# A change to a kernel

A Trainium2 kernel in raw Bass. Each change is traced through the code before it is run; then its result is given, and at the end why.

## The inputs

From the reference program:

~~~python
kernel_name = 'mk_decoder_preln_d1_seqx_r8_9d40ed'
~~~

The reference program's inputs, by name, type and shape:

~~~text
x: float32 [4, 512, 128]
ctx_1024: float32 [4, 77, 128]
L0_attn_w_norm_in: float32 [128]
L0_attn_conv_w: float32 [128, 4]
L0_attn_conv_b: float32 [128]
L0_attn_wq: float32 [128, 512]
L0_attn_wk: float32 [128, 512]
L0_attn_wv: float32 [128, 1024]
L0_attn_w_out: float32 [1024, 128]
L0_attn_w_spike: float32 [128, 512]
L0_attn_w_au: float32 [128, 64]
L0_attn_b_au: float32 [64]
L0_attn_w_ad: float32 [64, 512]
L0_attn_b_ad: float32 [512]
L0_attn_alpha_spike: float32 [1, 8, 64]
L0_attn_w_beta: float32 [128, 8]
L0_attn_b_beta: float32 [8]
L0_attn_beta_spike: float32 [1, 8, 64]
L0_attn_w_hn: float32 [8, 128]
L0_attn_w_u1: float32 [128, 64]
L0_attn_b_u1: float32 [64]
L0_attn_w_u2: float32 [64, 128]
L0_attn_b_u2: float32 [128]
L0_attn_w_ffn: float32 [128]
L0_attn_w_ff1: float32 [128, 512]
L0_attn_w_ff3: float32 [128, 512]
L0_attn_w_ff2: float32 [512, 128]
L0_xattn_Wq: float32 [128, 1024]
L0_xattn_bq: float32 [1024]
L0_xattn_Wk: float32 [128, 1024]
L0_xattn_bk: float32 [1024]
L0_xattn_Wv: float32 [128, 1024]
L0_xattn_bv: float32 [1024]
L0_xattn_Wo: float32 [1024, 128]
L0_xattn_bo: float32 [128]
L0_xattn_ln_gamma: float32 [128]
L0_xattn_ln_beta: float32 [128]
L0_ffn_k0: bool [256, 512]
L0_ffn_k1: bool [512, 512]
L0_ffn_k2: bool [512, 128]
L0_ffn_s0: float32 []
L0_ffn_s1: float32 []
L0_ffn_s2: float32 []
~~~

## The kernel

This version passes the check below. Parts that the changes do not touch are left out, as marked.

~~~python
from contextlib import ExitStack
import concourse.bass as bass
from concourse import mybir
P = 128
F32 = mybir.dt.float32
U32 = mybir.dt.uint32
U8 = mybir.dt.uint8
ACT = mybir.ActivationFunctionType
ALU = mybir.AluOpType
AX = mybir.AxisListType
VEC = {}
_at = 0
# ... lines 13 to 19 left out
def decoder_kernel(nc, x, ctx_in, vec_in, wq, wk, w_spike, wv, w_out, w_au, w_ad, w_beta, w_u1, w_u2,
                   w_ff1, w_ff3, w_ff2, Wq, Wk, Wv, Wo, k0, k1, k2, out):
    B, T, D = x.shape
    TOK = B * T
    NT = TOK // P
    DK, DV = 64, 128
# ... lines 26 to 28 left out
    LEVELS = 6
    R = w_au.shape[1]
    FT = w_ff1.shape[1] // P
    XP = Wq.shape[1] // P
    XH = 2 * XP
    S = ctx_in.shape[1]
    CTX = B * S
    assert D == P and 2 * DK == P and DV == P and T == 512 and HP == 4 and XP == 8
    ctx = ExitStack()
    with ctx:
        def sb(name, shape, dt=F32):
            return ctx.enter_context(nc.sbuf_tensor(name, shape, dt))
        def sem(name):
            return ctx.enter_context(nc.semaphore(name))
        banks = ctx.enter_context(nc.psum_tensor("banks", [P, 8 * 512], F32))
        bank = [banks[:, 512 * i:512 * i + 512] for i in range(8)]
# ... lines 45 to 61 left out
        def region(shape, of=work, cursor=used):
            n = 1
            for s in shape:
                n *= s
            flat = of[:, cursor[0]:cursor[0] + n]
            cursor[0] += n
            assert cursor[0] <= of.shape[1], cursor
            names = "abcd"[:len(shape)]
            if len(shape) == 1:
                return flat
            sizes = {c: s for c, s in zip(names[1:], shape[1:])}
            return flat.rearrange(f"p ({' '.join(names)}) -> p {' '.join(names)}", **sizes)
# ... lines 74 to 77 left out
        wbeta_rep = region([HP, 2, DK])
# ... lines 79 to 85 left out
        ROWS = P // GROUPS
# ... lines 87 to 105 left out
        rr, bh, bz, r2 = [region([NT]) for _ in range(4)]
# ... lines 107 to 115 left out
        assert NROW * DK == LEVELS * P
# ... lines 117 to 127 left out
        def by_batch(ps):
            return ps.rearrange("p (b t) -> p b t", b=B)
# ... lines 130 to 166 left out
        group_rows = [slice(ROWS * g, ROWS * g + ROWS) for g in range(GROUPS)]
        used[0] = 0
        wout_sb = region([2 * HP, D])
        ctx_sb = region([B, D])[0:S]
        rows_start = used[0]
        assert rows_start <= HP * P + HP * 2 * DK + HP * P
# ... lines 173 to 179 left out
        EA = spare_region([3, LEVELS + 1, HP, C])
# ... lines 181 to 190 left out
        tot_two = [[None] + [region([HP, C >> l]) for l in range(1, LEVELS)] for _ in range(2)]
# ... lines 192 to 253 left out
        head_rows = [slice(C * par, C * par + C) for par in range(2)]
# ... lines 255 to 258 left out
        def packed(ps, l):
            return ps[:, 0:HP * W].rearrange("p (a j t) -> p a j t", a=HP, t=1 << l)
# ... lines 261 to 263 left out
        crossed = [(par, 2 * ((par + swap) % 2) + s) for s in range(2) for swap in range(2) for par in range(2)]
        def from_head(par, hp):
            return head_rows[par], hp
        def to_time(par, hp):
            return head_rows[hp // 2], 2 * par + hp % 2
        class Round:
            def __init__(self, it):
                c = it // B
                self.it, self.b = it, it % B
                self.tok = slice(self.b * T + c * C, self.b * T + c * C + C)
                self.c = c
                self.two, self.three, self.four = it % 2, it % 3, it % 4
                self.chunk = slice(self.b * C, self.b * C + C)
# ... lines 277 to 295 left out
        with nc.Block() as block:
            @block.sync
            def _(sp):
# ... lines 299 to 314 left out
            def _(gp):
# ... lines 316 to 337 left out
                def scales(first, n, done):
                    cols = slice(first * B, (first + n) * B)
# ... lines 340 to 372 left out
                for par in range(2):
                    gp.tensor_copy(pick[:, ROWS + par:ROWS + par + 1], bdones[:, C * par:C * par + 1]).then_inc(pick_ok, 1)
# ... lines 375 to 380 left out
                for slot in range(3):
                    gp.tensor_copy(EA[:, slot, 0], eye.unsqueeze(1).broadcast_to([P, HP, C])).then_inc(zeroed, 1)
# ... lines 383 to 426 left out
            def _(ve):
# ... lines 428 to 468 left out
                def prefix(n, l):
                    ve.wait_ge(lvl_mm, n.it * LEVELS + l + 1)
                    ve.wait_ge(kq_ok, n.it * NKQ + l + 1)
                    if l == 0:
                        second = KQ[:, n.four].rearrange("p x a (j s) -> p x a j s", s=2)[:, :, :, :, 1]
                        by = aT[:, :, n.tok].rearrange("p a (j s) -> p a j s", s=2)[:, :, :, 0].unsqueeze(1)\
                            .broadcast_to([P, 2, HP, W])
                    else:
                        second = KQ[:, n.four].rearrange("p x a (j s t) -> p x a j s t", s=2, t=1 << l)[:, :, :, :, 1]
                        by = tot_two[n.two][l].rearrange("p a (j s) -> p a j s", s=2)[:, :, :, 0:1].unsqueeze(1)\
                            .broadcast_to([P, 2, HP, W >> l, 1 << l])
                        ve.wait_ge(tot_ok, n.it * NTOT + l)
                    ve.tensor_tensor(second, second, by, ALU.mult).then_inc(kq_ok, 1)
                def suffix(n, l):
# ... lines 483 to 487 left out
                    else:
                        by = tot_two[n.two][l].rearrange("p a (j s) -> p a j s", s=2)[:, :, :, 1:2]\
                            .broadcast_to([P, HP, W >> l, 1 << l])
                        ve.wait_ge(ks_ok, n.it * NKS + l)
                    ve.tensor_tensor(first, first, by, ALU.mult).then_inc(ks_ok, 1)
                def diagonal(n):
# ... lines 494 to 496 left out
                    ve.tensor_tensor(EA[:, n.three, LEVELS], diag_out, eye.unsqueeze(1).broadcast_to([P, HP, C]), ALU.mult)\
                        .then_inc(aq_ok, 1)
                    ve.wait_ge(aq_ok, n.it + 1)
                def keep(n, l):
                    late = late_mask[:, l].rearrange("p (j t) -> p j t", t=1 << l).bitcast(U32).unsqueeze(1).unsqueeze(1)\
                        .broadcast_to([P, 2, HP, W >> l, 1 << l])
                    pair = EA[:, n.three].rearrange("p e a t -> p e (a t)")[:, l:LEVELS + 1:LEVELS - l]
                    kept = pair.rearrange("p x (a j s t) -> p x a j s t", a=HP, s=2, t=1 << l)[:, :, :, :, 1]
# ... lines 505 to 515 left out
                def update(n, half):
                    ve.wait_ge(s_dec, n.it + 1)
                    ve.wait_ge(s_mm, n.it + 1)
                    heads = slice(2 * half, 2 * half + 2)
                    ve.tensor_tensor(state[:, n.b, heads, :], state[:, n.b, heads, :], value_out[:, heads], ALU.add)\
# ... lines 521 to 606 left out
                ve.tensor_copy(wbeta_rep, wbeta_sb.rearrange("p (a b) -> p a b", b=2).unsqueeze(3)
                               .broadcast_to([P, HP, 2, DK])).then_inc(gate_w, 1)
# ... lines 609 to 673 left out
            def _(pe):
# ... lines 675 to 724 left out
                def sum_squares(k, h):
# ... lines 726 to 731 left out
                    at = ROWS - norm_row(k, h)
                    for g, rows in enumerate(group_rows):
                        last = pe.matmul(bank[SS_BANK][rows, :], pick[:, at:at + ROWS], sq_buf[:, GROUPS * h + g, :],
                                         start=k <= 1 and h == 0, stop=k in (0, NPAIR - 1) and h == 1, skip_group_check=True)
                    last.then_inc(ss_mm, 1)
                def spread_norm(k, h):
# ... lines 738 to 746 left out
                    at = DK * norm_row(k, h)
                    for g, rows in enumerate(group_rows):
                        last = pe.matmul(bank[spread_bank(k, g)][:, :], spread[rows, at:at + 2 * DK],
# ... lines 750 to 825 left out
                def values(n):
                    pe.wait_ge(s_ok, n.it * 2)
                    pe.wait_ge(ksn_ok, min(n.it + 2, ROUNDS))
                    for par in range(2):
                        for half, to in enumerate(head_rows):
                            pe.matmul(value_out[to, 2 * par:2 * par + 2], hT[:, n.tok],
                                      wv_sb[:, 2 * half:2 * half + 2, par, :], start=True, stop=False,
# ... lines 833 to 848 left out
                def read_state(n, swap):
# ... lines 850 to 854 left out
                    for s in range(2):
                        for par in range(2):
                            hp = 2 * ((par + swap) % 2) + s
                            (rows, hp), (to, a) = from_head(par, hp), to_time(par, hp)
# ... lines 859 to 996 left out
            def _(ac):
                def square_rows(k):
                    ac.wait_ge(mean_ok, k + 1)
                    for b in range(B):
                        col = slice(k * B + b, k * B + b + 1)
                        last = ac.activation(hn(k)[:, b], of_pair(xn, k)[:, b], ACT.Square, bias=neg_mean[:, col],
                                             accum_out=square_sum[:, col])
# ... lines 1004 to 1009 left out
                def stairs():
                    ac.wait_ge(folded, NFOLD)
                    for g, rows in enumerate(group_rows):
                        last = ac.copy(spread[rows].rearrange("p (r d) -> p r d", d=DK),
                                       ident[rows, ROWS * g:ROWS * g + NROW].unsqueeze(2).broadcast_to([ROWS, NROW, DK]))
                    last.then_inc(spread_ok, 1)
                def normal(k):
                    ac.wait_ge(std_ok, 2 if k == 0 else 4)
                    for b in range(B):
                        col = slice(k * B + b, k * B + b + 1)
                        last = ac.activation(hn(k)[:, b], of_pair(xn, k)[:, b], ACT.Identity, bias=bh[:, col], scale=rr[:, col])
                    last.then_inc(hn_ok, 1)
                def centred(k):
                    ac.wait_ge(std_ok, 2 if k == 0 else 4)
                    for b in range(B):
                        col = slice(k * B + b, k * B + b + 1)
                        last = ac.activation(zn(k)[:, b], of_pair(xn, k)[:, b], ACT.Identity, bias=bz[:, col],
                                             scale=inv_std[:, col])
# ... lines 1028 to 1119 left out
                def keep_out(n):
                    ac.wait_ge(yout_mm, n.it + 1)
                    for par, dst in enumerate((qT, kT)):
                        ac.copy(dst[:, :, n.tok].rearrange("p (x s) t -> p s x t", s=2),
                                turned[:, 2 * par:2 * par + 2].rearrange("p s (x t) -> p s x t", x=2))\
# ... lines 1125 to 1179 left out
                soft_conv(2)
                keep_qk(4, 2)
                keep_h0(3)
                soft_conv(3)
                soft_au(2)
                keep_qk(6, 2)
                soft_au(3)
                norm_root(0)
                centred(0)
                centred(1)
                keep_z(0)
                centred(2)
                keep_z(1)
                centred(3)
                keep_z(2)
                keep_z(3)
                keep_qk(8, 4)
                soft_alpha(first[0])
                keep_qk(12, 1)
                soft_beta(first[0])
                keep_qk(13, 2)
                soft_alpha(first[1])
                keep_qk(15, 1)
                soft_beta(first[1])
                keep_qk(16, 2)
                soft_alpha(first[2])
                keep_qk(18, 2)
                soft_beta(first[2])
                keep_qk(20, 3)
                soft_alpha(first[3])
                keep_qk(23, 9)
                norm_root(1)
                for n in range(HP, NSD):
                    keep_drive(n)
                rounds(body)
        late = gates[:, :, :, :].rearrange("p g a t -> p (g a t)")
        late_at, used[0] = [0], rows_start
        def late_region(shape):
            return region(shape, late, late_at)
        wff1_sb = late_region([FT * P])
        wff3_sb = late_region([FT * P])
        wff2_sb = late_region([FT, D])
        Wq_sb = late_region([XP, P])
        Wk_sb = late_region([XP, P])
        Wv_sb = late_region([XP * P])
        Wo_sb = late_region([XP, D])
        N0 = k0.shape[1]
        F2 = N0 // P
        w0_sb = late_region([2, N0])
        w1_sb = late_region([F2, k1.shape[1]])
        w2_sb = late_region([F2, D])
        k0_sb = late_region([2 * N0 // 4]).bitcast(U8).rearrange("p (a n) -> p a n", a=2)
        k1_sb = late_region([F2 * k1.shape[1] // 4]).bitcast(U8).rearrange("p (a n) -> p a n", a=F2)
        k2_sb = late_region([F2 * D // 4]).bitcast(U8).rearrange("p (a n) -> p a n", a=F2)
        NTB = T // P
        Q2 = late_region([XP, T])
# ... lines 1236 to 1242 stand in the diff
        FH = hT[:, :].rearrange("p (f t) -> p f t", f=FT)
        smx = region([2, 3, XH])
        sq, cen, gate, y1, n0, x1, n1 = [region([T]) for _ in range(7)]
        y_t = region([T])
        sga, sgb, x2, n3 = [late_region([T]) for _ in range(4)]
        ao, n2 = sgb, sga
        u1_gate, u1_act = FH[0:R, 0], FH[0:R, 1]
        x_nat = region([T // P, D])
        s0x2 = region([1])
        s1x2 = region([1])
# ... lines 1253 to 1259 stand in the diff
            return qT[:, :, row(b)]
        def H2(b):
            return kT[:, :, row(b)]
# ... lines 1263 to 1269 stand in the diff
        n_rs, n_bc, n_out, cen_out = sem("n_rs"), sem("n_bc"), sem("n_out"), sem("cen_out")
        ff_mm, ff_sig, ff_mul, ff_ok = sem("ff_mm"), sem("ff_sig"), sem("ff_mul"), sem("ff_ok")
        ff2_mm, x1_ok, x_in = sem("ff2_mm"), sem("x1_ok"), sem("x_in")
        q2_mm, q2_ok = sem("q2_mm"), sem("q2_ok")
        cb_ok, kb_mm, kb_ok, vb_mm, vb_ok = sem("cb_ok"), sem("kb_mm"), sem("kb_ok"), sem("vb_mm"), sem("vb_ok")
        sc_mm, mx_ok, sub_done, exp_ok = sem("sc_mm"), sem("mx_ok"), sem("sub_done"), sem("exp_ok")
        turn_mm, turned_a, turned_v = sem("turn_mm"), sem("turned_a"), sem("turned_v")
        weigh_mm, xo_done, xo_late = sem("weigh_mm"), sem("xo_done"), sem("xo_late")
        row_out, kept = sem("row_out"), sem("kept")
        sum_ok, inv_ok, pr_ok = sem("sum_ok"), sem("inv_ok"), sem("pr_ok")
        wo_mm, wo_ok, x2_ok = sem("wo_mm"), sem("wo_ok"), sem("x2_ok")
        h1_mm, h1_ok, h2_mm, h2_ok = sem("h1_mm"), sem("h1_ok"), sem("h2_mm"), sem("h2_ok")
        h3_mm, y_ok, yt2_mm = sem("h3_mm"), sem("y_ok"), sem("yt2_mm")
        NORMS = 4
        CEN = 3
        TW_FF, TW_Q, TW_K, TW_V, TW_O, TW_SIGN = (16 * n for n in (3, 4, 5, 6, 7, 10))
        with nc.Block() as block:
            @block.sync
            def _(sp):
                for dst, src in ((wff1_sb, w_ff1), (wff3_sb, w_ff3),
                                 (wff2_sb, w_ff2.rearrange("(a p) d -> p a d", p=P)),
                                 (Wq_sb, Wq.rearrange("d (a n) -> d a n", a=XP)),
                                 (Wk_sb, Wk.rearrange("d (a n) -> d a n", a=XP)), (Wv_sb, Wv),
                                 (Wo_sb, Wo.rearrange("(a p) d -> p a d", p=P)),
                                 (k0_sb, k0.rearrange("(a p) n -> p a n", p=P)),
                                 (k1_sb, k1.rearrange("(a p) n -> p a n", p=P)),
                                 (k2_sb, k2.rearrange("(a p) n -> p a n", p=P))):
                    sp.dma_start(dst, src).then_inc(tw, 16)
                out_v = out.rearrange("b t d -> (b t) d").rearrange("(b n p) d -> b p n d", p=P, n=NTB)
                x_v = x.rearrange("b t d -> (b t) d").rearrange("(b n p) d -> b p n d", p=P, n=NTB)
                sp.dma_start(x_nat, x_v[0]).then_inc(x_in, 16)
                def store(b):
                    sp.wait_ge(row_out, b + 1)
                    sp.dma_start(out_v[b], y_t.rearrange("p (n d) -> p n d", n=NTB)).then_inc(kept, 16)
                for b in range(B):
                    if b + 1 < B:
                        sp.wait_ge(x1_ok, b + 1)
                        sp.dma_start(x_nat, x_v[b + 1]).then_inc(x_in, 16)
                    if b:
                        store(b - 1)
                store(B - 1)
# ... lines 1311 to 1317 stand in the diff
                gp.tensor_scalar(w2_sb, k2_sb, 2.0, -1.0, ALU.mult, ALU.add).then_inc(signs, 1)
                gp.wait_ge(signs, 3)
                gp.tensor_tensor(w0_sb[:, 0], w0_sb[:, 0], w0_sb[:, 1], ALU.subtract).then_inc(signs, 1)
                gp.tensor_scalar(s0x2, v("s0"), 2.0, None, ALU.mult).then_inc(signs, 1)
                gp.tensor_scalar(s1x2, v("s1"), 2.0, None, ALU.mult).then_inc(signs, 1)
                gp.tensor_tensor(centre_w, ident[:, :], mean_w[:, :], ALU.subtract).then_inc(signs, 1)
                def root(b, k):
                    gp.wait_ge(n_eps, b * NORMS + k + 1)
                    gp.tensor_tensor(stat[:, 1], stat[:, 0], half[:, 0:NTB], ALU.pow).then_inc(n_rs, 1)
                def normalise(b, n):
                    gp.wait_ge(inv_ok, b * NTB + n + 1)
                    gp.tensor_tensor(PR[:, n % 2], PR[:, n % 2],
                                     smx[:, n % 2, 2, :].unsqueeze(2).broadcast_to([P, XH, S]), ALU.mult)\
                        .then_inc(pr_ok, 1)
                for b in range(B):
                    root(b, 0)
                    root(b, 1)
                    for n in range(NTB):
                        normalise(b, n)
                    root(b, 2)
                    root(b, 3)
            @block.tensor
            def _(pe):
                def turn_context():
                    pe.wait_ge(ctx_ld, 16)
                    for j in range(B):
                        last = pe.transpose(bank[0][:, j * S:(j + 1) * S], ctx_sb[:, j, :], ident[0:S, 0:S])
                    last.then_inc(ctx_mm, 1)
                def centre(src):
                    pe.matmul(bank[2][:, :], centre_w, src, start=True, stop=True).then_inc(n_cen, 1)
                def mean_square(b, k):
                    pe.wait_ge(n_sq, b * NORMS + k + 1)
                    for n in range(NTB):
                        last = pe.matmul(bank[3][:, n:n + 1], sq[:, n * P:(n + 1) * P], mean_w[:, 0:1],
                                         start=True, stop=True)
                    last.then_inc(n_mm, 1)
                def spread_root(b, k):
                    pe.wait_ge(n_rs, b * NORMS + k + 1)
                    for n in range(NTB):
                        last = pe.matmul(bank[3][:, n * P:(n + 1) * P], stat[:, 1, n:n + 1].broadcast_to([P, P]),
                                         ident[:, :], start=True, stop=True)
                    last.then_inc(n_bc, 1)
                def front_u1(b):
                    if b:
                        pe.wait_ge(sub_done, b * 3 * NTB)
                    pe.matmul(bank[5][0:R, :], wu1_sb[:, :], zT[:, row(b)], start=True, stop=True).then_inc(u1_mm, 1)
                def front_out(b, heads):
                    for h in heads:
                        last = pe.matmul(bank[4][:, :], wout_sb[:, h, :], (qT, kT)[h % 2][:, h // 2, row(b)],
                                         start=h == 0, stop=h == 2 * HP - 1)
                        if h == 2 * HP - 1:
                            last.then_inc(at_mm, 1)
                def front_u2(b):
                    pe.wait_ge(u1_ok, b + 1)
                    pe.matmul(bank[5][:, :], wu2_sb[:, :], u1_act, start=True, stop=True).then_inc(u2_mm, 1)
                def connect_first(b):
# ... lines 1374 to 1378 left out
                def connect_second(b, f, ps, parts):
# ... lines 1380 to 1382 left out
                    for a in parts:
                        last = pe.matmul(ps[:, :], w1_sb[:, a, f * P:(f + 1) * P], H1(b)[:, a, :],
                                         start=a == 0, stop=a == F2 - 1)
                        if a == F2 - 1:
                            last.then_inc(h2_mm, 1)
                def connect_third(b):
                    pe.wait_ge(h2_ok, (b + 1) * F2)
                    for a in range(F2):
                        last = pe.matmul(bank[3][:, :], w2_sb[:, a, :], H2(b)[:, a, :], start=a == 0, stop=a == F2 - 1)
                    last.then_inc(h3_mm, 1)
                def turn_row(b):
                    pe.wait_ge(y_ok, b + 1)
                    for n in range(NTB):
                        last = pe.transpose(bank[3][:, n * P:(n + 1) * P], sga[:, n * P:(n + 1) * P], ident[:, :])
                    last.then_inc(yt2_mm, 1)
                def feed_forward(b):
                    pe.wait_ge(tw, TW_FF)
                    pe.wait_ge(n_out, b * NORMS + 1)
                    for f in range(FT):
                        if f == 1 and b:
                            pe.wait_ge(h1_ok, b * F2)
                        if f >= 2:
                            pe.wait_ge(ff_ok, b * FT + f - 1)
                        for j, w in enumerate((wff1_sb, wff3_sb)):
                            last = pe.matmul(bank[4 + 2 * (f % 2) + j][:, :], w[:, f * P:(f + 1) * P], n0,
                                             start=True, stop=True)
                        last.then_inc(ff_mm, 1)
                    for f in range(FT):
                        pe.wait_ge(ff_ok, b * FT + f + 1)
                        pe.matmul(bank[0][:, :], wff2_sb[:, f, :], FH[:, f, :], start=f == 0, stop=False,
                                  skip_group_check=True)
                    pe.wait_ge(x_in, b * 16 + 16)
                    for n in range(NTB):
                        last = pe.matmul(bank[0][:, n * P:(n + 1) * P], x_nat[:, n, :], ident[:, :],
                                         start=False, stop=True, skip_group_check=True)
                    last.then_inc(ff2_mm, 1)
                def keys(b):
                    pe.wait_ge(tw, TW_V)
                    pe.wait_ge(ctx_ok, 1)
                    for a in range(XP):
                        if a == 4 and b:
                            pe.wait_ge(h2_ok, (b - 1) * F2 + 1)
                        last = pe.matmul(bank[a // 4][:, (a % 4) * S:(a % 4 + 1) * S], Wk_sb[:, a, :],
                                         ctxT[:, b], start=True, stop=True)
                    last.then_inc(kb_mm, 1)
                def queries(b):
                    pe.wait_ge(n_out, b * NORMS + 2)
                    for a in range(XP):
                        if a >= 3:
                            pe.wait_ge(q2_ok, b * XP + a - 2)
                        pe.matmul(bank[4 + a % 3][:, :], Wq_sb[:, a, :], n1, start=True, stop=True).then_inc(q2_mm, 1)
                def context_values(b):
                    pe.wait_ge(cb_ok, b + 1)
                    pe.wait_ge(cen_out, b * CEN + 1)
                    for j in range(2):
                        last = pe.matmul((bank[2], bank[7])[j][0:S, :], cb, Wv_sb[:, j * 512:(j + 1) * 512],
                                         start=True, stop=True)
                    last.then_inc(vb_mm, 1)
# ... lines 1441 to 1452 stand in the diff
                    for q in (2 * half_of, 2 * half_of + 1):
                        done = turned_a if q % 2 == 0 else turned_v
                        if i or half_of:
                            pe.wait_ge(done, 2 * i + half_of)
                        for h in range(4):
                            last = pe.transpose(bank[q % 2][0:S, h * P:(h + 1) * P], PR[:, n % 2, 4 * q + h, :], ident[:, :])
                        last.then_inc(turn_mm, 1)
                def weigh(b, n):
                    i = b * NTB + n
                    pe.wait_ge(turned_a, 2 * i + 2)
                    pe.wait_ge(turned_v, 2 * i + 2)
                    if i:
                        pe.wait_ge(xo_done, 2 * i - b)
                    if b and n == 0:
                        pe.wait_ge(xo_late, b)
# ... lines 1468 to 1474 stand in the diff
                    pe.wait_ge(xo_late, b + 1)
                    for a in range(XP):
                        last = pe.matmul(bank[0][:, :], Wo_sb[:, a, :], XO[:, a, :], start=a == 0, stop=a == XP - 1)
                    last.then_inc(wo_mm, 1)
                def whole(b, f):
                    connect_second(b, f, bank[3], range(F2))
                def turn_over(n, ps):
                    for _ in range(n):
                        pe.matmul(ps[:, :], ident[:, :], zT[:, 0:T], start=True, stop=True, skip_group_check=True)
                for b in range(B + 1):
                    done, now = b - 1, b < B
                    if now:
                        if b == 0:
                            front_u1(b)
                            turn_context()
                            pe.wait_ge(wout_ok, 2 * HP)
                        front_out(b, (0,))
                    else:
                        turn_over(1, bank[4])
                    if b:
                        project_out(done)
                        if now:
                            front_u1(b)
                        pe.wait_ge(wo_ok, b)
                        pe.wait_ge(signs, 7)
                        centre(ao)
                    if now:
                        front_out(b, (1,))
                    else:
                        turn_over(1, bank[4])
                    if b:
                        if b >= 2:
                            pe.wait_ge(row_out, b - 1)
                        mean_square(done, 2)
                    if now:
                        front_out(b, (2, 3))
                    else:
                        turn_over(2, bank[4])
                    if b:
                        spread_root(done, 2)
                    if now:
                        front_out(b, (4, 5))
                    else:
                        turn_over(2, bank[4])
                    if b:
                        pe.wait_ge(x2_ok, b)
                        pe.wait_ge(cen_out, done * CEN + 2)
                        centre(x2)
                    if now:
                        front_out(b, (6,))
                    else:
                        turn_over(1, bank[4])
                    if b:
                        mean_square(done, 3)
                    if now:
                        front_out(b, (7,))
# ... lines 1531 to 1554 left out
                    if now:
# ... lines 1556 to 1564 left out
                        pe.wait_ge(q2_ok, (b + 1) * XP)
# ... lines 1566 to 1576 left out
                    for n in range(NTB):
                        if now:
                            turn_weights(b, n, 0)
                            if n + 2 < NTB:
                                scores(b, n + 2)
                            turn_weights(b, n, 1)
                        if b:
                            if n == 0:
                                whole(done, 3)
                            if n == 1:
                                connect_third(done)
                            if n == 2:
                                turn_row(done)
                        elif n < 2:
                            turn_over(2, bank[3])
                        if now:
                            if n == 0:
                                pe.wait_ge(vb_ok, b * 2 + 2)
                            weigh(b, n)
            @block.scalar
            def _(ac):
                def square(src, b, k):
                    if b or k:
                        ac.wait_ge(n_mm, b * NORMS + k)
                    ac.activation(sq, src, ACT.Square).then_inc(n_sq, 1)
                def keep_centred(b, k):
                    ac.wait_ge(n_cen, b * CEN + k)
                    square(bank[2][:, :], b, k)
                    if k == 1:
                        if b:
                            ac.wait_ge(n_out, b * NORMS)
                    else:
                        ac.wait_ge(n_out, b * NORMS + k)
                    ac.copy(cen, bank[2][:, :]).then_inc(cen_out, 1)
                def front_sig(b):
                    ac.wait_ge(u1_mm, b + 1)
                    ac.activation(u1_gate, bank[5][0:R, :], ACT.Sigmoid, bias=v("b_u1", 0, R)).then_inc(u1_sig, 1)
                def front_gate(b):
                    ac.wait_ge(u2_mm, b + 1)
                    if b:
                        ac.wait_ge(y1_ok, b)
                    ac.activation(gate, bank[5][:, :], ACT.Sigmoid, bias=v("b_u2")).then_inc(gate_ok, 1)
                def keep_first(b, f):
                    ac.wait_ge(h1_mm, b * F2 + f + 1)
                    ac.activation(H1(b)[:, f, :], bank[(6, 7, 0, 1)[f]][:, :], ACT.Relu, scale=s0x2).then_inc(h1_ok, 1)
                def keep_second(b, f):
                    ac.wait_ge(h2_mm, b * F2 + f + 1)
                    ac.activation(H2(b)[:, f, :], bank[3 if f else 1][:, :], ACT.Relu, scale=s1x2).then_inc(h2_ok, 1)
                def feed_sig(b):
                    for f in range(FT):
                        ac.wait_ge(ff_mm, b * FT + f + 1)
                        if f == 0 and b:
                            ac.wait_ge(x2_ok, b)
                        if f >= 2:
                            ac.wait_ge(ff_ok, b * FT + f - 1)
                        ac.activation((sga, sgb)[f % 2], bank[4 + 2 * (f % 2)][:, :], ACT.Sigmoid).then_inc(ff_sig, 1)
                def keep_keys(b):
                    ac.wait_ge(kb_mm, b + 1)
                    for j in range(2):
# ... lines 1636 to 1642 stand in the diff
                def keep_values(b):
                    ac.wait_ge(vb_mm, b + 1)
                    for j in range(2):
                        ac.copy(VB[:, j * 512:(j + 1) * 512], (bank[2], bank[7])[j][0:S, :]).then_inc(vb_ok, 1)
                def exponent(b, n):
                    ac.wait_ge(sub_done, (b * NTB + n) * 3 + 3)
                    ac.activation(PR[:, n % 2], PR[:, n % 2], ACT.Exp, scale=DK ** -0.5).then_inc(exp_ok, 1)
                def keep_turned(b, n, q):
                    i = b * NTB + n
                    if i:
                        ac.wait_ge(weigh_mm, i)
                    ac.wait_ge(turn_mm, i * 4 + q + 1)
                    ac.copy(PT[:, 4 * q:4 * q + 4, :], bank[0][0:S, :].rearrange("p (h t) -> p h t", h=4))\
                        .then_inc(turned_a, 1)
                def keep_weighed(b, n):
                    ac.wait_ge(weigh_mm, b * NTB + n + 1)
                    for j in range(2 if n + 1 < NTB else 1):
                        for a in range(4):
                            last = ac.activation(XO[:, 4 * j + a, n * P:(n + 1) * P],
                                                 (bank[2], bank[7])[j][:, a * P:(a + 1) * P], ACT.Identity,
                                                 bias=v("bv", 4 * j + a))
                        last.then_inc(xo_done, 1)
                def keep_row(b):
                    ac.wait_ge(yt2_mm, b + 1)
# ... lines 1667 to 1673 stand in the diff
                        front_sig(b)
                    if b == 0:
                        ac.wait_ge(ctx_mm, 1)
                        ac.copy(ctxT, bank[0][:, 0:B * S].rearrange("p (b s) -> p b s", b=B)).then_inc(ctx_ok, 1)
                    if b:
                        keep_centred(done, 2)
                        keep_centred(done, 3)
                    if now:
                        front_gate(b)
                    if b:
                        keep_first(done, 0)
                        keep_first(done, 1)
                    if now:
                        ac.wait_ge(y1_ok, b + 1)
                        square(y1, b, 0)
                    if b:
                        keep_first(done, 2)
                        keep_first(done, 3)
                    if now:
                        if b:
                            ac.wait_ge(vb_mm, b)
                        ac.copy(cb, ctxT[:, b]).then_inc(cb_ok, 1)
                        feed_sig(b)
                    if b:
                        keep_second(done, 0)
                    if now:
                        keep_centred(b, 1)
                        keep_keys(b)
                        keep_values(b)
                        for a in range(XP):
                            ac.wait_ge(q2_mm, b * XP + a + 1)
                            ac.activation(Q2[:, a, :], bank[4 + a % 3][:, :], ACT.Identity, bias=v("bq", a)).then_inc(q2_ok, 1)
                        exponent(b, 0)
                    if b:
                        keep_second(done, 1)
                        keep_second(done, 2)
                    if now:
                        exponent(b, 1)
                    for n in range(NTB):
                        if now:
                            keep_turned(b, n, 0)
                            if n:
                                keep_weighed(b, n - 1)
                            keep_turned(b, n, 2)
                        if b and n == 0:
                            keep_second(done, 3)
                        if now and n + 2 < NTB:
                            exponent(b, n + 2)
                        if b and n == 2:
                            keep_row(done)
                    if now:
                        keep_weighed(b, NTB - 1)
            @block.vector
            def _(ve):
                def factors(b, k):
                    ve.wait_ge(n_mm, b * NORMS + k + 1)
                    ve.tensor_scalar(stat[:, 0], bank[3][:, 0:NTB], EPS[k], None, ALU.add).then_inc(n_eps, 1)
                    if k:
                        ve.wait_ge(cen_out, b * CEN + k)
                    ve.wait_ge(n_bc, b * NORMS + k + 1)
                def front_act(b):
                    ve.wait_ge(u1_sig, b + 1)
                    ve.scalar_tensor_tensor(u1_act, bank[5][0:R, :], v("b_u1", 0, R), u1_gate,
                                            ALU.add, ALU.mult).then_inc(u1_ok, 1)
                def front_y1(b):
                    ve.wait_ge(gate_ok, b + 1)
                    ve.wait_ge(at_mm, b + 1)
                    ve.tensor_tensor(gate, gate, bank[4][:, :], ALU.mult).then_inc(gated, 1)
                    ve.wait_ge(gated, b + 1)
                    ve.tensor_tensor(y1, gate, zT[:, row(b)], ALU.add).then_inc(y1_ok, 1)
                def add_attention(b):
                    ve.wait_ge(wo_mm, b + 1)
                    ve.scalar_tensor_tensor(ao, bank[0][:, :], v("bo"), n1, ALU.add, ALU.add).then_inc(wo_ok, 1)
                def after_attention(b):
                    factors(b, 2)
                    if b:
                        ve.wait_ge(yt2_mm, b)
                    ve.scalar_tensor_tensor(n2, cen, v("ln_gamma"), bank[3][:, :], ALU.mult, ALU.mult)\
                        .then_inc(n_out, 1)
                    ve.wait_ge(n_out, b * NORMS + 3)
                    ve.scalar_tensor_tensor(x2, n2, v("ln_beta"), x1, ALU.add, ALU.add).then_inc(x2_ok, 1)
                    factors(b, 3)
                    ve.tensor_tensor(n3, cen, bank[3][:, :], ALU.mult).then_inc(n_out, 1)
                def feed_forward(b):
                    factors(b, 0)
                    ve.scalar_tensor_tensor(n0, y1, v("w_ffn"), bank[3][:, :], ALU.mult, ALU.mult).then_inc(n_out, 1)
                    for f in range(FT):
                        g = (sga, sgb)[f % 2]
                        ve.wait_ge(ff_sig, b * FT + f + 1)
                        ve.tensor_tensor(g, g, bank[4 + 2 * (f % 2)][:, :], ALU.mult).then_inc(ff_mul, 1)
                        ve.wait_ge(ff_mul, b * FT + f + 1)
                        ve.tensor_tensor(FH[:, f, :], g, bank[5 + 2 * (f % 2)][:, :], ALU.mult).then_inc(ff_ok, 1)
                    ve.wait_ge(ff2_mm, b + 1)
                    ve.tensor_tensor(x1, y1, bank[0][:, :], ALU.add).then_inc(x1_ok, 1)
                    factors(b, 1)
                    ve.tensor_tensor(n1, cen, bank[3][:, :], ALU.mult).then_inc(n_out, 1)
                def less_max(b, n):
# ... lines 1771 to 1784 stand in the diff
                    ve.wait_ge(exp_ok, i + 1)
                    ve.tensor_reduce(smx[:, n % 2, 1, :], PR[:, n % 2], AX.X, ALU.add).then_inc(sum_ok, 1)
                    ve.wait_ge(sum_ok, i + 1)
                    ve.reciprocal(smx[:, n % 2, 2, :], smx[:, n % 2, 1, :]).then_inc(inv_ok, 1)
                def keep_turned(b, n, q):
                    i = b * NTB + n
                    if i:
                        ve.wait_ge(weigh_mm, i)
                    ve.wait_ge(turn_mm, i * 4 + q + 1)
                    ve.tensor_copy(PT[:, 4 * q:4 * q + 4, :],
                                   bank[1][0:S, :].rearrange("p (h t) -> p h t", h=4)).then_inc(turned_v, 1)
                def keep_weighed_late(b):
                    ve.wait_ge(weigh_mm, (b + 1) * NTB)
                    for a in range(4):
                        last = ve.tensor_scalar(XO[:, 4 + a, (NTB - 1) * P:], bank[7][:, a * P:(a + 1) * P],
                                                v("bv", 4 + a), None, ALU.add)
                    last.then_inc(xo_late, 1)
                def keep_y(b):
                    ve.wait_ge(h3_mm, b + 1)
                    ve.scalar_tensor_tensor(sga, bank[3][:, :], v("s2"), x2, ALU.mult, ALU.add).then_inc(y_ok, 1)
                for b in range(B + 1):
                    done, now = b - 1, b < B
                    if b:
                        add_attention(done)
                    if now:
                        front_act(b)
                    if b:
                        after_attention(done)
                    if now:
                        front_y1(b)
                        feed_forward(b)
                        less_max(b, 0)
                        inverse_sum(b, 0)
                        less_max(b, 1)
                        for n in range(NTB):
                            keep_turned(b, n, 1)
                            if n + 1 < NTB:
                                inverse_sum(b, n + 1)
                            keep_turned(b, n, 3)
                            if n + 2 < NTB:
                                less_max(b, n + 2)
                            if b and n == 1:
                                keep_y(done)
                        keep_weighed_late(b)
                    else:
                        keep_y(done)
_OUT = "out_dram"
def pack_vectors(a, np):
    rows = {
        "conv_w": a["L0_attn_conv_w"], "conv_b": a["L0_attn_conv_b"][:, None],
        "w_norm": a["L0_attn_w_norm_in"][:, None], "b_ad": a["L0_attn_b_ad"].reshape(-1, P).T,
        "alpha_spike": a["L0_attn_alpha_spike"].reshape(-1, P).T,
        "beta_spike": a["L0_attn_beta_spike"].reshape(-1, P).T,
        "b_au": a["L0_attn_b_au"][:, None], "b_u1": a["L0_attn_b_u1"][:, None],
        "b_u2": a["L0_attn_b_u2"][:, None], "w_hn": a["L0_attn_w_hn"].T,
        "w_ffn": a["L0_attn_w_ffn"][:, None],
# ... lines 1841 to 1848 left out
    for name, (at, n) in VEC.items():
        r = rows[name]
        packed[:r.shape[0], at:at + n] = r
# ... lines 1852 to 1872 left out
~~~

## The check

Each version is built for the chip and then run in the instruction-level simulator with its race detector on. The run must end, and the outputs must be finite and agree with the reference within bounds. A version can fail by a data race, a semaphore race, a deadlock, NaN or inf, wrong values, a read of memory that it has not written, or a refusal by the build. The simulator fills memory that was never written with NaN and refuses most reads of bytes that still belong to an earlier tile.

## Change 1, to the kernel above

~~~diff
--- before.py
+++ after.py
@@ -1236,7 +1236,7 @@
         XO = Q2
         ctxT = region([B, S])
         cb = region([S])
-        KB = region([XP, 2, S])
+        KB = region([XP, S])
         VB = region([XH * DK])[0:S]
         PR = region([2, XH, S])
         PT = region([XH, P])[0:S]
@@ -1253,7 +1253,10 @@
         EPS = (1e-6, 1e-5, 1e-5, 1e-5)
         centre_w = region([P])
         stat = region([2, NTB])
-        NP3 = [(0, 3), (3, 3), (6, 2)]
+        EVEN = [6, 7, 0, 1, 2, 3, 4, 5]
+        PLACES = [(5, 6, 6), (4, 0, 6), (6, 12, 4)]
+        def place(a, par):
+            return (4 + par, a, 6 * par + a) if a < 6 else (6, 2 * par + a - 6, 12 + 2 * par + a - 6)
         def row(b):
             return slice(b * T, b * T + T)
         def H1(b):
@@ -1263,7 +1266,6 @@
         tw = sem("tail_w")
         signs = sem("signs")
         ctx_mm, ctx_ok = sem("ctx_mm"), sem("ctx_ok")
-        kb_zero = sem("kb_zero")
         at_mm, u1_mm, u1_sig, u1_ok = sem("at_mm"), sem("u1_mm"), sem("u1_sig"), sem("u1_ok")
         u2_mm, gate_ok, gated, y1_ok = sem("u2_mm"), sem("gate_ok"), sem("gated"), sem("y1_ok")
         n_cen, n_sq, n_mm, n_eps = sem("n_cen"), sem("n_sq"), sem("n_mm"), sem("n_eps")
@@ -1311,7 +1313,6 @@
                 sp.wait_ge(kept, 16 * B)
             @block.gpsimd
             def _(gp):
-                gp.memset(KB, 0.0).then_inc(kb_zero, 1)
                 gp.wait_ge(tw, TW_SIGN)
                 gp.tensor_scalar(w0_sb, k0_sb, 2.0, -1.0, ALU.mult, ALU.add).then_inc(signs, 1)
                 gp.tensor_scalar(w1_sb, k1_sb, 2.0, -1.0, ALU.mult, ALU.add).then_inc(signs, 1)
@@ -1441,12 +1442,14 @@
                 def scores(b, n):
                     if b or n:
                         pe.wait_ge(sub_done, (b * NTB + n) * 3)
-                    for j, (a0, na) in enumerate(NP3):
-                        for a in range(na):
-                            last = pe.matmul(bank[4 + j][:, a * 2 * S:(a + 1) * 2 * S],
-                                             Q2[:, a0 + a, n * P:(n + 1) * P],
-                                             KB[:, a0 + a].rearrange("p x s -> p (x s)"), start=True, stop=True)
-                        last.then_inc(sc_mm, 1)
+                    for pair in zip(EVEN, range(XP)):
+                        for par, a in enumerate(pair):
+                            rows = slice(DK * par, DK * par + DK)
+                            at, col, _ = place(a, par)
+                            last = pe.matmul(bank[at][:, col * S:(col + 1) * S], Q2[rows, a, n * P:(n + 1) * P],
+                                             KB[rows, a], start=True, stop=True)
+                            if (a, par) in ((5, 1), (5, 0), (7, 1)):
+                                last.then_inc(sc_mm, 1)
                 def turn_weights(b, n, half_of):
                     i = b * NTB + n
                     pe.wait_ge(pr_ok, i + 1)
@@ -1468,7 +1471,7 @@
                     for h in range(XH):
                         a, par = h // 2, h % 2
                         last = pe.matmul((bank[2], bank[7])[a // 4][DK * par:DK * par + DK, (a % 4) * P:(a % 4 + 1) * P],
-                                         VB[:, h * DK:(h + 1) * DK], PT[:, h, :], start=True, stop=True)
+                                         VB[:, h * DK:(h + 1) * DK], PT[:, place(a, par)[2], :], start=True, stop=True)
                     last.then_inc(weigh_mm, 1)
                 def project_out(b):
                     pe.wait_ge(xo_done, (b + 1) * (2 * NTB - 1))
@@ -1636,7 +1639,7 @@
                         for par in range(2):
                             rows = slice(DK * par, DK * par + DK)
                             for a in range(4):
-                                last = ac.activation(KB[rows, 4 * j + a, par, :],
+                                last = ac.activation(KB[rows, 4 * j + a, :],
                                                      bank[j][rows, a * S:(a + 1) * S], ACT.Identity,
                                                      bias=vec[rows, VEC["bk"][0] + 4 * j + a:VEC["bk"][0] + 4 * j + a + 1])
                             last.then_inc(kb_ok, 1)
@@ -1667,7 +1670,6 @@
                     if b:
                         ac.wait_ge(kept, 16 * b)
                     ac.copy(y_t, bank[3][:, :]).then_inc(row_out, 1)
-                ac.wait_ge(kb_zero, 1)
                 for b in range(B + 1):
                     done, now = b - 1, b < B
                     if now:
@@ -1771,14 +1773,14 @@
                     i = b * NTB + n
                     if i >= 2:
                         ve.wait_ge(turn_mm, (i - 1) * 4)
-                    for j, (a0, na) in enumerate(NP3):
-                        heads = slice(2 * a0, 2 * (a0 + na))
-                        ps = bank[4 + j][:, 0:2 * na * S].rearrange("p (h s) -> p h s", s=S)
+                    for j, (at, p0, np_) in enumerate(PLACES):
+                        heads = slice(p0, p0 + np_)
+                        ps = bank[at][:, 0:np_ * S].rearrange("p (h s) -> p h s", s=S)
                         ve.wait_ge(sc_mm, i * 3 + j + 1)
                         ve.tensor_reduce(smx[:, n % 2, 0, heads], ps, AX.X, ALU.max).then_inc(mx_ok, 1)
                         ve.wait_ge(mx_ok, i * 3 + j + 1)
                         ve.tensor_tensor(PR[:, n % 2, heads, :], ps,
-                                         smx[:, n % 2, 0, heads].unsqueeze(2).broadcast_to([P, 2 * na, S]),
+                                         smx[:, n % 2, 0, heads].unsqueeze(2).broadcast_to([P, np_, S]),
                                          ALU.subtract).then_inc(sub_done, 1)
                 def inverse_sum(b, n):
                     i = b * NTB + n
~~~

### Trace

1. The hunks in order.
 - `KB` shrinks from `[XP, 2, S]` to `[XP, S]`, so `VB`, `PR`, `PT` and later `region` buffers move down by 8·S floats.
 - `NP3` is replaced by `EVEN`, `PLACES` and `place(a, par)`.
 - Semaphore `kb_zero` is dropped, and so is `gp.memset(KB, 0.0)`.
 - `scores` issues 16 matmuls of 64 contraction rows into banks 4, 5 and 6, with `sc_mm` raised on three of them.
 - `weigh` reads `PT` at `place(a, par)[2]`.
 - `keep_keys` writes `KB[rows, 4*j+a, :]`.
 - ScalarE loses `ac.wait_ge(kb_zero, 1)`.
 - `less_max` walks `PLACES` over banks 5, 4, 6.

2. `KB` space and layout. The region total falls, so the cursor assertion cannot newly fail. Could a moved buffer land on something live? `used[0] = rows_start` places all tail regions above `wout_sb` and `ctx_sb`, and `KB` lies above `rows_start`, so the shift stays in the range the tail already reuses after the first Block. The bitcast `k0_sb`, `k1_sb`, `k2_sb` are `late_region` and do not move.

3. Does anyone need the removed zeros? The old product took all 128 rows with one half zero. The new one reads `KB[rows, a]` with `rows` = 0:64 or 64:128. `keep_keys` writes, for j in 0..1, par in 0..1, a in 0..3, `KB[rows, 4*j+a, :]`, which is 8 values of a on both halves: every element. Nothing unwritten is read. The bias and source rows match the destination rows. `kb_ok` still rises 4 times per b, as before, because the par loop is unchanged. The PE wait on `kb_ok` stands in lines left out; its counts need no change.

4. The removed wait. ScalarE's first tail instruction is now `front_sig`, which waits `u1_mm`. GpSimd's first is `gp.wait_ge(tw, TW_SIGN)`. Neither relied on the memset for another order, and the printed tail names `kb_zero` nowhere else after the edit.

5. `place` by hand. (0,0) gives (4,0,0); (5,0) gives (4,5,5); (0,1) gives (5,0,6); (5,1) gives (5,5,11). (6,0) gives (6,0,12); (7,0) gives (6,1,13); (6,1) gives (6,2,14); (7,1) gives (6,3,15). The 16 positions are distinct and cover 0..15. `PLACES` reads bank 5 to positions 6..11, bank 4 to 0..5, bank 6 to 12..15, so column and position agree. At most 6·S columns are used per bank, the same as the old 3·2·S.

6. Issue order in `scores`. The pairs are (6,0), (7,1), (0,2), (1,3), (2,4), (3,5), (4,6), (5,7), even head first. The banks run 6,5,6,5,4,5,4,5,4,5,4,5,4,6,4,6. Increment 1 is (a=5, par=1), the twelfth matmul; odd a = 0..5 have all been issued, so bank 5 is full. Increment 2 is (5,0), the fifteenth; bank 4 has a = 0..5. Increment 3 is (7,1), the sixteenth; bank 6 has all four columns. `less_max` waits `i*3+1` for bank 5, `i*3+2` for bank 4, `i*3+3` for bank 6. Matched: for i=0 counts 1,2,3; for i=5 counts 16,17,18; for the last i of a sequence, 3i+1 to 3i+3.

7. Could increment 3 overtake increment 2, since (5,0) and (7,1) sit in different row tiles and may run together? The Trainium skill's TensorE page states that matmuls complete in program order, even concurrent tiles. The counts therefore mean what they say.

8. A bank conflict among TensorE writes? The Trainium skill's PSUM page warns that two row tiles must not write one bank × quadrant at once. Neighbours in the list always have different banks: 6/5, 5/6, 6/5, 5/4, and so on to 4/6, 6/4, 4/6. Banks 4 and 5 are each written by one row tile only. Bank 6 has (6,0) and (7,0) from rows 0:64 as matmuls 1 and 3, then (6,1) and (7,1) from rows 64:128 as matmuls 14 and 16. No semaphore stands between them. Ten matmuls do, and five of those are on rows 0:64; that row tile must stream (0,0) after (7,0) and so on, and starts and ends are in program order. By the time (6,1) starts, (4,0) has started on rows 0:64, so (7,0) has finished streaming. Only a detector that demands a semaphore regardless of distance would object; this stays as a residual risk.

9. Full-array to half-array hand-over. `queries` writes banks 4..6 with 128 rows; `pe.wait_ge(q2_ok, (b + 1) * XP)` is printed after them, and ScalarE's `q2_ok` means those results were read. Where the first `scores` stands relative to it is in left-out lines. Later `scores(b, n+2)` waits `sub_done >= 3(i)` with i the new index, so all three reads of the preceding tile are over, both for races with VectorE and for bank 6 going from rows 64:128 back to rows 0:64.

10. Bank 4 at a new sequence: `front_out(b, (0,))` for b=1 has no `sub_done` wait ahead of it. Did reordering bank 4 to second place open a race? `turn_weights` for the last tile waits `pr_ok`, which follows `inv_ok`, `sum_ok`, `exp_ok` and `sub_done >= 3i+3`. All three subtractions are complete before `front_out`.

11. `start=True` clears bits over a whole bank, but each score column is one complete matmul and nothing accumulates there, so data already written survives.

12. Softmax chain. `smx[:, n%2, 0, heads]` and `PR[:, n%2, heads, :]` are both indexed by position; exp, sum, reciprocal and `normalise` cover all 16. `turn_weights` transposes positions 4q..4q+3 into `PT[:, 4q+h]`. `weigh` pairs `VB` of real head h=2a+par with `PT` at that head's position, e.g. h=1 uses position 6 and h=12 uses 12, h=13 uses 14. The values agree. The broadcast shape `[P, np_, S]` matches `ps`.

13. Operands. `Q2[rows, a, 128 tokens]` and `KB[rows, a]` both start at partition 0 or both at 64, legal row tile starts, and contract 64 rows. Output is 128 partitions × S columns, within one bank. Reuse of `KB` at the next b: `keep_keys` waits `kb_mm >= b+1`, raised by matmuls issued after all scores of b-1 and completing after them.

14. Weighing. No certain fault appears. The riskiest access is bank 6 written by two row tiles inside one `scores`; `EVEN = [6, 7, 0, ...]` puts ten matmuls between them and in-order completion closes it. The forecast is a pass, with a data race report on bank 6 as the main alternative.

Verdict before the run: it passes the check (chance of passing: 80 in 100).

### Result

The version failed with a data race.

~~~text
PsumBankConflict: PSUM bank conflict (core 0): PE WRITE(banks) and the earlier PE WRITE(banks) both use PSUM bank 6, partitions 0-31, and nothing orders them: the earlier instruction is PE instruction #7787 and engine PE is only synchronized with PE instructions through #7784. PSUM collision: two Tensor Engine matmuls from different row tiles (stationary operands at SBUF partitions 0 and 64, tiling mode 64x128) write the same PSUM bank quadrant (partitions 0-127 and 0-127) without ordering. The PE array runs different row tiles of one tiling mode concurrently; on trn2 this is NRT error 1004 (PSUM_COLLISION) at 4 or more fp32 columns per matmul and silently wrong sums at 1-2 columns.
Prior Instruction I-18231 :  PE Matmult out=[dt.float32@banks_set+3149:[[4096, 128], [1, 77]]] in=[dt.float32@work_set+2460:[[13800, 64], [1, 77]], dt.float32@gates_set+13696:[[16384, 64], [1, 128]]] start_tensor_calc=True stop_tensor_calc=True tile_size=(64, 128) tile_position=(0, 0) 
Current Instruction I-18242 :  PE Matmult out=[dt.float32@banks_set+3226:[[4096, 128], [1, 77]]] in=[dt.float32@work_set+885583:[[13800, 64], [1, 77]], dt.float32@gates_set+1061760:[[16384, 64], [1, 128]]] start_tensor_calc=True stop_tensor_calc=True tile_size=(64, 128) tile_position=(64, 0) 
~~~

## Trying a fix

Step 8 named it. Offsets 3149 and 3226 are bank 6, columns 1 and 2: (7,0) from partition 0 and (6,1) from 64. Matmul distance orders nothing. Before (6,1), PE must await a completion; `sc_mm`, raised by (5,1) after (7,0), supplies one without another semaphore.

~~~diff
--- before.py
+++ after.py
@@ -1447,4 +1447,6 @@
                             rows = slice(DK * par, DK * par + DK)
                             at, col, _ = place(a, par)
+                            if (a, par) == (6, 1):
+                                pe.wait_ge(sc_mm, (b * NTB + n) * 3 + 1)
                             last = pe.matmul(bank[at][:, col * S:(col + 1) * S], Q2[rows, a, n * P:(n + 1) * P],
                                              KB[rows, a], start=True, stop=True)
~~~

The count 3i+1 is reached only by (5,1), the twelfth matmul, which completes after (6,0) and (7,0), so both later bank 6 writes are ordered behind them. The increment precedes the wait in PE order, so no deadlock arises, and the other two increments follow it. Banks 4 and 5 keep one row tile each. A fault hidden in the later weighing or a left-out line remains the main risk. Chance of passing: 88 in 100.

The patched version passed the check.

The run confirms that waiting on `sc_mm` inside `scores` orders bank 6, in the check; the patched version was not run on a chip. The patch cures the fault and keeps the split. Because it awaits (5,1), a later completion than (7,0), it gives up any overlap of (6,1) with the tail of that twelfth matmul. The printed `scores` shows no other bank shared by two row tiles within a pass.

## Why change 1 failed

The deciding rule is in the message and on the Trainium skill's PSUM page: row tiles may not write one bank at the same time, and software must synchronize them. Before the change, every score matmul took all 128 rows, so there was one row tile. On a chip the page reports an error or wrong sums for colliding writes; here the intervening matmuls make overlap look unlikely, but they are not synchronization.

The trace in hindsight. Step 8 found the exact pair, and its counts of ten and five are right. It then set the pair aside as a residual risk: "Only a detector that demands a semaphore regardless of distance would object". Step 14 went further, saying that "in-order completion closes it".

The assumption was that program order and intervening work count as ordering between row tiles. The PSUM page cited in that same step leaves the synchronization to software. The inference also stopped at "(7,0) has finished streaming" and did not account for the drain into PSUM.

In-order completion helps only once something waits on a completion. The patched version does so; in the failing one, the wait on `sub_done` ahead of the sixteen matmuls orders a pass after the reads of earlier ones, as step 9 says, and does nothing within a pass.

To carry over. When full-height matmuls are split into row tiles, list for each PSUM bank which row tiles write it. Where two of one tiling mode do in the same quadrants, require, before the second writes, an explicit drain of PE or a wait that can pass only after the first tile's write has completed, such as a wait on its completion, on that of a later matmul, or on another engine's read that waited for it; issue order and intervening matmuls alone do not count.
